# A change to a kernel

A Trainium2 kernel in Tile. Each change is traced through the code before it is run; then its result is given, and at the end why.

## The inputs

From the reference program:

~~~python
kernel_name = 'mk_hybrid_d2_jaxref_r8_1fa5bc'
~~~

The reference program's inputs, by name, type and shape:

~~~text
L0_attn_a_x: float32 [32, 256, 128]
L0_attn_a_ln_gamma: float32 [128]
L0_attn_a_ln_beta: float32 [128]
L0_attn_a_in_w_f: float32 [512, 128]
L0_attn_a_conv_w_f: float32 [256, 1, 4]
L0_attn_a_conv_b_f: float32 [256]
L0_attn_a_xp_w_f: float32 [40, 256]
L0_attn_a_dtp_w_f: float32 [256, 8]
L0_attn_a_dtp_b_f: float32 [256]
L0_attn_a_A_log_f: float32 [256, 16]
L0_attn_a_D_f: float32 [256]
L0_attn_a_out_w_f: float32 [128, 256]
L0_attn_a_in_w_b: float32 [512, 128]
L0_attn_a_conv_w_b: float32 [256, 1, 4]
L0_attn_a_conv_b_b: float32 [256]
L0_attn_a_xp_w_b: float32 [40, 256]
L0_attn_a_dtp_w_b: float32 [256, 8]
L0_attn_a_dtp_b_b: float32 [256]
L0_attn_a_A_log_b: float32 [256, 16]
L0_attn_a_D_b: float32 [256]
L0_attn_a_out_w_b: float32 [128, 256]
L0_attn_a_proj_w: float32 [128, 256]
L0_attn_a_proj_b: float32 [128]
L0_attn_b_A: float32 [128, 128]
L0_attn_b_B: float32 [128, 128]
L0_attn_b_C: float32 [128, 128]
L0_attn_b_gamma: float32 [128]
L0_attn_b_beta: float32 [128]
L0_ffn_dw_kernel: float32 [128, 1, 3]
L0_ffn_dw_bias: float32 [128]
L0_ffn_pw_w: float32 [128, 128]
L0_ffn_pw_b: float32 [128]
L0_ffn_router_w: float32 [8, 128]
L0_ffn_router_b: float32 [8]
L0_ffn_expert_w: float32 [8, 128, 128]
L0_ffn_expert_b: float32 [8, 128]
L0_ffn_out_w: float32 [128, 128]
L0_ffn_out_b: float32 [128]
L0_ffn_norm_w: float32 [128]
L0_ffn_ff_down_w: float32 [32, 128]
L0_ffn_ff_down_b: float32 [32]
L0_ffn_ff_up_w: float32 [128, 32]
L0_ffn_ff_up_b: float32 [128]
L1_attn_a_qkv_w: float32 [128, 384]
L1_attn_a_qkv_b: float32 [384]
L1_attn_a_rq_w: float32 [128, 32]
L1_attn_a_rq_b: float32 [32]
L1_attn_a_rkv_w: float32 [128, 64]
L1_attn_a_rkv_b: float32 [64]
L1_attn_a_rout_w: float32 [32, 128]
L1_attn_a_rout_b: float32 [128]
L1_attn_a_out_w: float32 [128, 128]
L1_attn_a_out_b: float32 [128]
L1_attn_a_gl_w: float32 [8, 1]
L1_attn_a_gr_w: float32 [8, 1]
L1_attn_b_Wq: float32 [128, 128]
L1_attn_b_Wk: float32 [128, 128]
L1_attn_b_Wv: float32 [128, 128]
L1_attn_b_Wo: float32 [128, 128]
L1_ffn_ln_gamma: float32 [128]
L1_ffn_ln_beta: float32 [128]
L1_ffn_router_w: float32 [128, 8]
L1_ffn_gate_up_w: float32 [8, 128, 1024]
L1_ffn_down_w: float32 [8, 512, 128]
L1_ffn_shared_gate_up_w: float32 [128, 256]
L1_ffn_shared_down_w: float32 [128, 128]
~~~

## The kernel

This version passes the check below. Parts that the changes do not touch are left out, as marked.

~~~python
# ... lines 1 to 4 stand in the diff
import concourse.bacc as bacc
import concourse.bass as bass
import concourse.tile as tile
from concourse import mybir
from concourse._compat import with_exitstack
# ... lines 10 to 15 stand in the diff
PSUM = bass.MemoryType.PSUM
P = 128
B, L = 32, 256
NT = B * L
CH = 512
NCH = NT // CH
DI, DS, DTR, DCONV = 256, 16, 8, 4
E = 8
# ... lines 24 to 29 stand in the diff
    first: Any
    second: Any
    window: bool
    own: int
class Packed:
    def __init__(self):
        self.parts, self.at, self.n = [], {}, 0
    def add(self, name, a):
        a = np.asarray(a)
        a = a.reshape(a.shape[0], -1)
        self.parts.append(a)
        self.at[name] = (self.n, a.shape[0], a.shape[1])
        self.n += a.shape[1]
    def array(self, rows):
        out = np.zeros((rows, self.n), np.float32)
        for (start, r, w), a in zip(self.at.values(), self.parts):
            out[:r, start : start + w] = a
        return out
    def view(self, t, name):
        start, r, w = self.at[name]
        return t[0:r, start : start + w]
# ... lines 51 to 60 left out
def pack_inputs(i):
    mam, com, att, row, taps = (Packed() for _ in range(5))
# ... lines 63 to 114 left out
    att.add("rout_b", col(i[p + "rout_b"]))
    att.add("aout", i[p + "out_w"])
    att.add("aout_b", col(i[p + "out_b"]))
    for n in ("gl", "gr"):
        g = np.zeros((H, HD, H, HD), np.float32)
        for h in range(H):
            g[h, :, h, :] = i[p + n + "_w"]
        att.add(n, g.reshape(P, P))
    p = "L1_attn_b_"
    swap = np.arange(P) ^ 1
    for n in ("Wq", "Wk"):
        for x in range(2):
            att.add(f"{n}{x}", spaced(i[p + n].T, x))
            att.add(f"{n}s{x}", spaced(i[p + n][swap].T, x))
    att.add("Wv", i[p + "Wv"].T)
    att.add("Wo", i[p + "Wo"].T)
    p = "L1_ffn_"
    att.add("f1_g", col(i[p + "ln_gamma"]))
    att.add("f1_b", col(i[p + "ln_beta"]))
# ... lines 134 to 141 stand in the diff
    c.add("ident", np.eye(P, dtype=np.float32))
    c.add("center", np.eye(P, dtype=np.float32) - np.float32(1.0 / P))
    c.add("mean", np.full((P, 1), 1.0 / P, np.float32))
    c.add("mhalf", np.full((P, 8), -0.5, np.float32))
    c.add("states", (np.arange(P)[:, None] % 32 == np.arange(32)[None]).astype(np.float32))
    c1 = Packed()
    c1.add("rev", np.tile(np.arange(E, 0, -1, dtype=np.float32), (P, 4)))
    feat = np.arange(P)
    par = (feat[:, None] // 16) % 2 == np.arange(2)[None]
    c1.add("par", par.astype(np.float32))
    c1.add("ninth", (feat[:, None] % 16 == HD).astype(np.float32))
    for x in range(2):
        pk, dn = np.zeros((2, 8, 16, H, HD), np.float32)
        for h in range(8):
            pk[h, :HD, 8 * x + h, :] = np.eye(HD)
# ... lines 157 to 162 stand in the diff
        for j in range(2):
            h = 2 * pr + j
            rv[j * NLAT : (j + 1) * NLAT, pr, h * HD : (h + 1) * HD] = 1.0
    c1.add("rvmask", rv)
    half = HD // 2
    inv = np.float32(10000.0) ** (-np.arange(half, dtype=np.float32) * np.float32(2.0) / np.float32(HD))
    ang = (np.arange(L, dtype=np.float32)[:, None] * inv[None]).astype(np.float32)
    at = (feat % HD) // 2
    used = (feat % 16 < HD)[:, None]
    cos = np.cos(ang)[:, at].T * used
    sin = np.sin(ang)[:, at].T * np.where(feat % 2 == 0, -1.0, 1.0)[:, None] * used
    c1.add("cosq", cos * SCALE)
    c1.add("sinq", sin * SCALE)
    c1.add("cosk", cos)
    c1.add("sink", sin)
    q = np.arange(P)[:, None]
    k = np.arange(L)[None]
# ... lines 180 to 182 left out
    first = (k < q)[:, :P]
    window = (k < q1) & (k >= q1 - P) & (k >= 1)
    lat = np.arange(NLAT)[None]
    masks = np.concatenate(
        [
            np.eye(P),
            add_mask(first, 4),
# ... lines 190 to 195 left out
        axis=1,
    ).astype(ml_dtypes.bfloat16)
    return c, c1, masks
@with_exitstack
def hybrid_kernel(ctx: ExitStack, tc, x_d, out_d, d, packs):
    nc = tc.nc
    mam, com, att, row, tap, cst, cst1 = (packs[k] for k in ("mam", "com", "att", "row", "tap", "cst", "cst1"))
# ... lines 203 to 209 stand in the diff
        nc.sync.dma_start(xs[c], x_d[:, c * CH : (c + 1) * CH])
    nc.scalar.dma_start(row_t, d["row"].partition_broadcast(P))
    late_t = {}
# ... lines 213 to 219 stand in the diff
    ident = K("ident")
    def two(ap):
        return ap.rearrange("p (b t) -> p b t", b=2)
    def spread_rstd(pool, ps, sq, eps):
        vps = ps.tile([P, CH], F32, tag="m", name="vps")
        for t in range(4):
            nc.tensor.matmul(vps[:, t : t + 1], sq[:, t * P : (t + 1) * P], K("mean"), start=True, stop=True)
        var = pool.tile([P, 4], F32, tag="ln_var", name="var")
        nc.vector.tensor_scalar_add(var, vps[:, 0:4], eps)
        rstd = pool.tile([P, 4], F32, tag="ln_rstd", name="rstd")
        nc.gpsimd.tensor_tensor(rstd, var, K("mhalf")[:, 0:4], ALU.pow)
        rb = ps.tile([P, CH], F32, tag="m", name="rb")
        for t in range(4):
            nc.tensor.matmul(
                rb[:, t * P : (t + 1) * P], rstd[:, t : t + 1].to_broadcast([P, P]), ident, start=True, stop=True
            )
        return rb
    def norm(pool, ps, src):
        cps = ps.tile([P, CH], F32, tag="m", name="cps")
        nc.tensor.matmul(cps, K("center"), src, start=True, stop=True)
        sq = pool.tile([P, CH], F32, tag="ln_sq", name="sq")
        nc.scalar.activation(sq, cps, AF.Square)
        xc = pool.tile([P, CH], F32, tag="ln_xc", name="xc")
        nc.scalar.copy(xc, cps)
        return xc, spread_rstd(pool, ps, sq, 1e-5)
    def layernorm_steps(pool, ps, src, out):
        cps = ps.tile([P, CH], F32, tag="m", name="cps")
        nc.tensor.matmul(cps, K("center"), src, start=True, stop=True)
        sq = pool.tile([P, CH], F32, tag="ln_sq", name="sq", bufs=1)
        nc.scalar.activation(sq, cps, AF.Square)
        xc = pool.tile([P, CH], F32, tag="ln_xc", name="xc", bufs=1)
        nc.scalar.copy(xc, cps)
        yield
        vps = ps.tile([P, CH], F32, tag="m", name="vps")
        for t in range(4):
            nc.tensor.matmul(vps[:, t : t + 1], sq[:, t * P : (t + 1) * P], K("mean"), start=True, stop=True)
        var = pool.tile([P, 4], F32, tag="ln_var", name="var")
        nc.vector.tensor_scalar_add(var, vps[:, 0:4], 1e-5)
        rstd = pool.tile([P, 4], F32, tag="ln_rstd", name="rstd")
        nc.gpsimd.tensor_tensor(rstd, var, K("mhalf")[:, 0:4], ALU.pow)
# ... lines 260 to 268 stand in the diff
        xc, rb = norm(pool, ps, src)
        nc.vector.tensor_mul(out, xc, rb)
    def pipeline(make, every, count=NCH):
        active, c, n = [], 0, 0
        while c < count or active:
            if c < count and n % every == 0:
                active.append(make(c))
                c += 1
            n += 1
            for g in list(active):
                if next(g, "end") == "end":
                    active.remove(g)
    with ExitStack() as ph:
# ... lines 282 to 288 stand in the diff
        with tc.tile_pool(name="mtap", bufs=1) as tp, tc.tile_pool(name="mprep", bufs=2, space=PSUM) as pp:
            tap_t = tp.tile([P, tap.n], F32, name="tap_t")
            nc.scalar.dma_start(tap_t, d["tap"].partition_broadcast(P))
            for k, s in enumerate("fb"):
                wconv[s] = wp.tile([P, DCONV, DI], F32, name="wconv" + s)
                at, _, w = tap.at[s]
                taps = tap_t[:, at : at + w].rearrange("p (j c) -> p j c", j=DCONV)
# ... lines 296 to 299 left out
                A[s] = wp.tile([P, 32], F32, name="A" + s)
                nc.vector.tensor_scalar_mul(A[s], ea, -1.0)
                wout[s] = wp.tile([P, 2, P], F32, name="wout" + s)
                skip[s] = wp.tile([P, 2, P], F32, name="skip" + s)
                pw = M("proj").rearrange("p (h o) -> p h o", h=2)[:, k, :]
                for h in range(2):
                    wps = pp.tile([P, CH], F32, tag="w", name="wps")
                    nc.tensor.matmul(wps[:, 0:P], M("out" + s)[:, h * P : (h + 1) * P], pw, start=True, stop=True)
                    nc.vector.tensor_copy(wout[s][:, h, :], wps[:, 0:P])
                    nc.vector.tensor_scalar_mul(skip[s][:, h, :], ident, M("D" + s)[:, h : h + 1])
        PAD = DCONV - 1
        NX = DTR + 2 * DS
        p2 = ph.enter_context(tc.tile_pool(name="m2", bufs=2))
        ps = ph.enter_context(tc.tile_pool(name="mps", bufs=2, space=PSUM))
# ... lines 314 to 321 left out
        def unit(k):
            c, s = k // 2, "fb"[k % 2]
            x, xnp = xs[c], xpad[c % 2]
            if s == "f":
                cps = ps.tile([P, CH], F32, tag="m", name="cps")
                nc.tensor.matmul(cps, K("center"), x, start=True, stop=True)
                sq = p2.tile([P, CH], F32, tag="ln_sq", name="sq", bufs=1)
                nc.scalar.activation(sq, cps, AF.Square)
                xc = p2.tile([P, CH], F32, tag="ln_xc", name="xc", bufs=1)
                nc.scalar.copy(xc, cps)
                yield
                vps = ps.tile([P, CH], F32, tag="m", name="vps")
                for t in range(4):
                    nc.tensor.matmul(vps[:, t : t + 1], sq[:, t * P : (t + 1) * P], K("mean"), start=True, stop=True)
                var = p2.tile([P, 8], F32, tag="ln_var", name="var")
                nc.vector.tensor_scalar_add(var[:, 0:4], vps[:, 0:4], 1e-5)
                nc.vector.tensor_scalar(var[:, 4:8], vps[:, 0:4], 1.0 + 1e-5, 1e-10, ALU.mult, ALU.add)
                rstd = p2.tile([P, 8], F32, tag="ln_rstd", name="rstd")
                nc.gpsimd.tensor_tensor(rstd, var, K("mhalf"), ALU.pow)
                yield
                rb = ps.tile([P, CH], F32, tag="m", name="rb")
                for t in range(4):
                    nc.tensor.transpose(rb[:, t * P : (t + 1) * P], rstd[:, t : t + 1].to_broadcast([P, P]), ident)
                xin = p2.tile([P, CH], F32, tag="xin", name="xin", bufs=1)
# ... lines 346 to 348 left out
                rb = ps.tile([P, CH], F32, tag="m", name="rb")
# ... lines 350 to 353 left out
                xg = p2.tile([P, CH], F32, tag="xin", name="xg", bufs=1)
# ... lines 355 to 362 left out
            for h in range(2):
                ips = ps.tile([P, CH], F32, tag="m", name="ips")
                for j in range(DCONV):
                    at = j if s == "f" else 2 * PAD - j
# ... lines 367 to 389 left out
            for h in range(2):
                tps = ps.tile([P, CH], F32, tag="m", name="tps")
                nc.tensor.matmul(tps, M("dtp" + s)[:, h * P : (h + 1) * P], xdbl[0:DTR, :], start=True, stop=True)
                bias = M("dtp_b" + s)[:, h : h + 1]
# ... lines 394 to 403 left out
            for h in range(2):
                lg = p2.tile([P, CH], F32, tag=f"lg{h}", name="lg", bufs=1)
# ... lines 406 to 440 left out
                    t = p2.tile([P, 4, CH], F32, tag="wide" + n, name="wide" + n)
# ... lines 442 to 445 left out
            wide = [load(0)]
            for _ in range(8):
                yield
            for h in range(2):
# ... lines 450 to 452 left out
                yps = ps.tile([P, CH], F32, tag="y", name="yps")
                nc.tensor.matmul(yps, skip[s][:, h, :], act[:, h, :], start=True, stop=False, skip_group_check=True)
                for g in range(4):
                    prods = []
                    for k in range(4):
                        dA = ps.tile([P, CH], F32, tag="dA", name="dA")
                        at = 16 * h + 4 * g + k
# ... lines 460 to 476 left out
                    for k in range(4):
                        nc.tensor.matmul(
                            yps[32 * k : 32 * k + 32, :],
                            K("states"),
# ... lines 481 to 488 left out
                nc.vector.tensor_mul(yg, yps, gate[:, h, :])
                outs[s, h] = yg
            yield
            if s == "b":
                ops = ps.tile([P, CH], F32, tag="m", name="ops")
                for n, (q, h) in enumerate((q, h) for q in "fb" for h in range(2)):
                    nc.tensor.matmul(ops, wout[q][:, h, :], outs[q, h], start=(n == 0), stop=(n == 3))
                nc.vector.scalar_tensor_tensor(x, ops, M("proj_b"), x, ALU.add, ALU.add)
# ... lines 497 to 508 stand in the diff
    rqbs = late.tile([32, 1], F32, name="rqbs")
    with tc.tile_pool(name="prep", bufs=1, space=PSUM) as pp:
        for j in range(3):
            nc.vector.tensor_scalar_mul(pwf[:, j, :], W("pw"), W("dw")[:, j : j + 1])
# ... lines 513 to 516 left out
    def route(pool, ps, src, weight, bias):
        lps = ps.tile([P, CH], F32, tag="m", name="lps")
        for t in range(4):
            nc.tensor.matmul(
                lps[:, t * E : (t + 1) * E], src[:, t * P : (t + 1) * P], weight, start=True, stop=True
            )
        def new(tag, shape=(P, 4, E)):
            return pool.tile(list(shape), F32, tag="rt_" + tag, name="rt_" + tag)
        def wide(ap):
            return ap.unsqueeze(2).to_broadcast([P, 4, E])
        rev = K("rev").rearrange("p (t e) -> p t e", t=4)
        l3 = lps[:, 0 : 4 * E].rearrange("p (t e) -> p t e", t=4)
        lg = new("lg")
        if bias is None:
            nc.vector.tensor_copy(lg, l3)
        else:
            nc.vector.tensor_add(lg, l3, bias.unsqueeze(1).to_broadcast([P, 4, E]))
        def best(v, tag):
            top = new("top" + tag, (P, 4))
            nc.vector.tensor_reduce(top, v, AX.X, ALU.max)
            eq = new("eq" + tag)
            nc.vector.tensor_tensor(eq, v, wide(top), ALU.is_equal)
            nc.vector.tensor_mul(eq, eq, rev)
            first = new("first" + tag, (P, 4))
            nc.vector.tensor_reduce(first, eq, AX.X, ALU.max)
            one = new("one" + tag)
            nc.vector.tensor_tensor(one, eq, wide(first), ALU.is_equal)
            return top, one
        top1, one1 = best(lg, "1")
        rest = new("rest")
        nc.vector.scalar_tensor_tensor(rest, one1, -3.0e38, lg, ALU.mult, ALU.add)
        top2, one2 = best(rest, "2")
        gap = new("gap", (P, 4))
        nc.vector.tensor_sub(gap, top2, top1)
        th = new("th", (P, 4))
        nc.scalar.activation(th, gap, AF.Tanh, scale=0.5)
        w1, w2 = new("w1", (P, 4)), new("w2", (P, 4))
        nc.vector.tensor_scalar(w1, th, -0.5, 0.5, ALU.mult, ALU.add)
        nc.vector.tensor_scalar(w2, th, 0.5, 0.5, ALU.mult, ALU.add)
        nc.vector.tensor_mul(one1, one1, wide(w1))
        nc.vector.tensor_mul(one2, one2, wide(w2))
        rw = new("rw")
        nc.vector.tensor_add(rw, one1, one2)
        return rw
    def spread_weight(ps, rw, e, bufs):
        wps = ps.tile([P, CH], F32, tag="w", name="wps", bufs=bufs)
        for t in range(4):
            nc.tensor.matmul(
                wps[:, t * P : (t + 1) * P], rw[:, t, e : e + 1].to_broadcast([P, P]), ident, start=True, stop=True
            )
        return wps
    def l0_ffn():
        with ExitStack() as ph:
            p2 = ph.enter_context(tc.tile_pool(name="f0", bufs=2))
            p3 = ph.enter_context(tc.tile_pool(name="f0b", bufs=3))
            ps = ph.enter_context(tc.tile_pool(name="f0ps", bufs=2, space=PSUM))
            exp_w = W("exp_w").rearrange("p (e o) -> p e o", e=E)
            for c in range(NCH):
# ... lines 575 to 577 left out
                xin = xp[:, :, 2 : L + 2]
                xc, rb = norm(p2, ps, x)
                nc.vector.tensor_mul(xin, two(xc), two(rb))
                cps = ps.tile([P, CH], F32, tag="e", name="cps")
# ... lines 582 to 586 left out
                rw = route(p2, ps, x1, W("rt0"), R("rt0_b"))
                comb = p2.tile([P, CH], F32, tag="comb", name="comb")
                for e in range(E):
# ... lines 590 to 593 left out
                    wps = spread_weight(ps, rw, e, 2)
# ... lines 595 to 603 left out
                sq = p2.tile([P, CH], F32, tag="ln_sq", name="sq")
                nc.scalar.activation(sq, t, AF.Square)
                rr = spread_rstd(p2, ps, sq, 1e-6)
                hh = p2.tile([P, CH], F32, tag="hh", name="hh")
# ... lines 608 to 616 left out
    def rnn():
        with ExitStack() as ph:
            p1 = ph.enter_context(tc.tile_pool(name="r1", bufs=1))
            p2 = ph.enter_context(tc.tile_pool(name="r2", bufs=2))
            ps = ph.enter_context(tc.tile_pool(name="rps", bufs=2, space=PSUM))
            xin = p1.tile([P, B, L], F32, name="xin")
# ... lines 623 to 674 left out
    def attend(pools, qT, kT, kb, values, nms, masks, out):
        p2, p3, ps = pools
# ... lines 677 to 799 left out
        last = None
        for x in range(2):
# ... lines 802 to 817 left out
            last = (x, av, end_of(step), e1)
# ... lines 819 to 824 left out
        rden = p2.tile([P, CH], F32, tag="rden", name="rden", bufs=1)
# ... lines 826 to 832 left out
    def attention_buffers(pool):
        vbs, nms = [], []
        for n in range(8):
            v = pool.tile([P, H, 32], F32, name=f"vb{n}")
            nc.gpsimd.memset(v, 0.0)
            pair = v.rearrange("p (g i) f -> p g (i f)", i=2)
# ... lines 839 to 841 left out
        for n in range(4):
            m = pool.tile([P, 2 * P], F32, name=f"nm{n}")
            nc.gpsimd.memset(m, 0.0)
            nms.append(m)
        def of(c):
            k = 4 * (c % 2)
            return [vbs[k : k + 2], vbs[k + 2 : k + 4]], [nms[0:2], nms[2:4]]
        return of
    def project_values(ps, src, weight, bias, vb):
        for j in range(2):
            vps = ps.tile([P, CH], F32, tag="m", name="vps")
            nc.tensor.matmul(vps[:, 0:P], src[:, j * P : (j + 1) * P], weight, start=True, stop=True)
            flat = vb[j].rearrange("p h f -> p (h f)")
            diag = bass.AP(flat.tensor, flat.offset, [list(flat.ap[0]), [64, 8], [48, 2], [1, HD]])
            v3 = vps[:, 0:P].rearrange("p (g i f) -> p g i f", g=8, i=2)
            if bias is None:
                nc.vector.tensor_copy(diag, v3)
            else:
                nc.vector.tensor_add(diag, v3, bias.rearrange("p (g i f) -> p g i f", g=8, i=2))
    mo = P
# ... lines 862 to 868 stand in the diff
            p3 = ph.enter_context(tc.tile_pool(name="a3", bufs=2))
            ps = ph.enter_context(tc.tile_pool(name="aps", bufs=2, space=PSUM))
            buffers = attention_buffers(p1)
            bq, bk = p1.tile([P, 2], F32, name="bq"), p1.tile([P, 2], F32, name="bk")
            for y in range(2):
                nc.vector.tensor_scalar_mul(bq[:, y : y + 1], W(f"abq{y}"), SCALE)
                nc.vector.tensor_add(bk[:, y : y + 1], W(f"abk{y}"), K("ninth"))
            def latents(xin, lat):
                pool4 = p2.tile([P, 2 * NLAT], F32, tag="pool4", name="pool4")
                nc.vector.tensor_reduce(pool4, xin.rearrange("p (l f) -> p l f", f=4), AX.X, ALU.add)
                pool8 = p2.tile([P, 2, 2, NLAT], F32, tag="pool8", name="pool8")
                nc.gpsimd.tensor_copy(
                    pool8, pool4.rearrange("p (b l) -> p b l", b=2).unsqueeze(2).to_broadcast([P, 2, 2, NLAT])
                )
                rps = ps.tile([P, CH], F32, tag="m", name="rps")
                nc.tensor.matmul(rps[0:32, :], W("rq"), xin, start=True, stop=True)
                rq = p2.tile([32, CH], F32, tag="rq", name="rq", bufs=1)
                nc.scalar.activation(rq, rps[0:32, :], AF.Identity, bias=rqbs, scale=SCALE)
# ... lines 887 to 901 left out
                for b in range(2):
                    vps = ps.tile([P, CH], F32, tag="m", name="vps")
# ... lines 904 to 949 left out
                for b in range(2):
                    tps = ps.tile([P, 2, L], F32, tag="m", name="tps")
                    for j in range(2):
                        for a in range(2):
                            g = j * LH + 2 * a
                            nc.tensor.transpose(
                                tps[:, a, j * P : (j + 1) * P],
                                prs[b][:, g : g + 2, :].rearrange("p g l -> p (g l)"),
                                ident,
                            )
                    pt = p2.tile([P, 2, L], F32, tag="lpt", name="pt")
                    nc.scalar.copy(pt, tps)
                    pts.append(pt)
                    yield
                lps = ps.tile([P, CH], F32, tag="m", name="lps")
                for b in range(2):
                    for a in range(2):
                        nc.tensor.matmul(
                            lps[0:32, b * L : (b + 1) * L],
# ... lines 969 to 971 left out
                            stop=(a == 1),
                        )
                nc.scalar.copy(lat, lps[0:32, :])
                nc.gpsimd.memset(two(lat)[:, :, 0:4], 0.0)
# ... lines 976 to 982 stand in the diff
                    for n, full, bias in (("q", qT, bq), ("k", kT, bk)):
                        pps = ps.tile([P, CH], F32, tag="m", name="pps")
                        nc.tensor.matmul(pps, W(f"a{n}{y}"), xin, start=True, stop=True)
                        t = p2.tile([P, CH], F32, tag=f"{n}T{y}", name=f"{n}T{y}", bufs=2 if n == "q" else 3)
                        nc.scalar.activation(
                            t, pps, AF.Identity, bias=bias[:, y : y + 1], scale=SCALE if n == "q" else 1.0
                        )
                        full.append(t)
                        if n == "k":
                            kb.append(by_parity(p2, t, f"kb{y}", 1))
# ... lines 993 to 995 left out
                side = latents(xin, lat)
                vbs, nms = buffers(c)
                def values(b):
                    project_values(ps, xin[:, b * L : (b + 1) * L], W("wv"), R("bv"), vbs[b])
                    return vbs[b]
                for k, _ in enumerate(attend((p2, p3, ps), qT, kT, kb, values, nms, masks_a, local)):
# ... lines 1002 to 1004 left out
                for _ in side:
# ... lines 1006 to 1009 left out
                rem = p2.tile([P, CH], F32, tag="rem", name="rem", bufs=1)
                nc.scalar.activation(rem, rps, AF.Identity, bias=W("rout_b"))
                yield
# ... lines 1013 to 1019 stand in the diff
                nc.vector.tensor_scalar(gt, gt, 0.5, 0.5, ALU.mult, ALU.add)
                nc.vector.tensor_mul(gt, gt, local)
                nc.vector.tensor_add(gt, gt, rem)
                yield
                ops = ps.tile([P, CH], F32, tag="m", name="ops")
# ... lines 1025 to 1032 stand in the diff
            p3 = ph.enter_context(tc.tile_pool(name="c3", bufs=2))
            ps = ph.enter_context(tc.tile_pool(name="cps", bufs=2, space=PSUM))
# ... lines 1035 to 1041 stand in the diff
                    for n in "qk":
                        t = p2.tile([P, CH], F32, tag=f"rot{n}{y}", name=f"rot{n}{y}", bufs=2 if n == "q" else 3)
                        u = p2.tile([P, CH], F32, tag="rot2", name="u")
                        for w, tab, dst in ((f"W{n}{y}", "cos" + n, t), (f"W{n}s{y}", "sin" + n, u)):
                            rps = ps.tile([P, CH], F32, tag="m", name="rps")
                            nc.tensor.matmul(rps, W(w), xin, start=True, stop=True)
                            nc.vector.tensor_mul(two(dst), two(rps), K(tab).unsqueeze(1).to_broadcast([P, 2, L]))
                        if n == "q":
                            nc.gpsimd.tensor_add(t, t, u)
                        else:
                            nc.vector.scalar_tensor_tensor(t, u, K("ninth"), t, ALU.add, ALU.add)
                            kb.append(by_parity(p2, t, f"kb{y}", 1))
                        rot[n, y] = t
                        yield
                o = p2.tile([P, CH], F32, tag="o", name="o")
                vbs, nms = buffers(c)
                def values(b):
                    project_values(ps, xin[:, b * L : (b + 1) * L], W("Wv"), None, vbs[b])
                    return vbs[b]
                yield from attend(
                    (p2, p3, ps), *([rot[n, y] for y in range(2)] for n in "qk"), kb, values, nms, masks_b, o
                )
                ops = ps.tile([P, CH], F32, tag="m", name="ops")
# ... lines 1065 to 1128 stand in the diff
    cst, cst1, masks = shape_constants()
    arrays = {
        "x": np.ascontiguousarray(i["L0_attn_a_x"].reshape(NT, P).T),
        "mam": mam.array(P),
        "com": com.array(P),
        "att": att.array(P),
        "gu": gu,
        "dn": dn,
        "row": row.array(1),
# ... lines 1138 to 1140 left out
        "masks": np.ascontiguousarray(masks),
    }
    nc = bacc.Bacc("TRN2", target_bir_lowering=False, num_devices=1)
    d = {
        n: nc.dram_tensor(f"in_{n}", a.shape, BF16 if n == "masks" else F32, kind="ExternalInput").ap()
# ... lines 1146 to 1154 left out
~~~

## The check

Each version is built for the chip and then run in the instruction-level simulator with its race detector on. The run must end, and the outputs must be finite and agree with the reference within bounds. A version can fail by a data race, a semaphore race, a deadlock, NaN or inf, wrong values, a read of memory that it has not written, or a refusal by the build. The simulator fills memory that was never written with NaN and refuses most reads of bytes that still belong to an earlier tile. Tile gives a tile its slot at its first write; tiles of one tag take their slots in the order in which the code first writes them, while other ready work may be reordered; a deadlock over slots is found when the kernel is built.

## Change 1, to the kernel above

~~~diff
--- before.py
+++ after.py
@@ -1,4 +1,4 @@
-from contextlib import ExitStack
+from contextlib import ExitStack, nullcontext
 from typing import Any, NamedTuple
 import ml_dtypes
 import numpy as np
@@ -10,6 +10,8 @@
 from concourse.bass_utils import run_bass_kernel_spmd
 F32 = mybir.dt.float32
 BF16 = mybir.dt.bfloat16
+I32 = mybir.dt.int32
+U32 = mybir.dt.uint32
 AF = mybir.ActivationFunctionType
 ALU = mybir.AluOpType
 AX = mybir.AxisListType
@@ -24,6 +26,10 @@
 H, HD = 16, 8
 LH, NLAT = 4, 64
 FF = 512
+ROWS = NT
+BLK = 512
+NBLK = 2 * NT // BLK + E - 1
+SPARE = E * ROWS + (E - 1) * BLK
 NEG = -1.0e30
 SCALE = float(1.0 / np.sqrt(HD))
 class Masks(NamedTuple):
@@ -134,8 +140,8 @@
     att.add("rt1", i[p + "router_w"])
     att.add("sgu", i[p + "shared_gate_up_w"])
     att.add("sdn", i[p + "shared_down_w"])
-    gu = np.ascontiguousarray(i[p + "gate_up_w"].transpose(1, 0, 2))
-    dn = np.ascontiguousarray(i[p + "down_w"].reshape(E, FF // P, P, P).transpose(2, 0, 1, 3))
+    gu = np.ascontiguousarray(i[p + "gate_up_w"])
+    dn = np.ascontiguousarray(i[p + "down_w"].reshape(E, FF // P, P, P).transpose(0, 2, 1, 3))
     return mam, com, att, row, taps, gu, dn
 def shape_constants():
     c = Packed()
@@ -157,6 +163,12 @@
             dn[h, HD, 8 * x + h, :] = 1.0
         c1.add(f"pack{x}", pk.reshape(P, P))
         c1.add(f"den{x}", dn.reshape(P, P))
+    c1.add("earlier", (np.arange(P)[:, None] < np.arange(P)[None]).astype(np.float32))
+    c1.add("ones", np.ones((P, P), np.float32))
+    c1.add("region", np.tile(np.arange(E, dtype=np.float32) * ROWS, (P, 1)))
+    c1.add("filled", np.arange(0, NT, BLK, dtype=np.float32)[None])
+    c1.add("upto", (np.arange(E)[None] <= np.arange(E)[:, None]).astype(np.float32).reshape(1, -1))
+    c1.add("block", np.arange(NBLK, dtype=np.float32)[None])
     c1.add("lheads", (np.arange(32)[:, None] // HD == np.arange(LH)[None]).astype(np.float32))
     rv = np.zeros((P, 2, 32), np.float32)
     for pr in range(2):
@@ -203,7 +215,6 @@
     keep = ctx.enter_context(tc.tile_pool(name="keep", bufs=1))
     xs = [keep.tile([P, CH], F32, name=f"x{c}") for c in range(NCH)]
     cst_t = keep.tile([P, cst.n], F32, name="cst_t")
-    com_t = keep.tile([P, com.n], F32, name="com_t")
     row_t = keep.tile([P, row.n], F32, name="row_t")
     nc.sync.dma_start(cst_t, d["cst"])
     for c in range(NCH):
@@ -213,7 +224,7 @@
     def K(name):
         return cst.view(cst_t, name) if name in cst.at else cst1.view(late_t["cst1"], name)
     def W(name):
-        return com.view(com_t, name) if name in com.at else att.view(late_t["att"], name)
+        return com.view(late_t["com"], name) if name in com.at else att.view(late_t["att"], name)
     def R(name):
         s, _, w = row.at[name]
         return row_t[:, s : s + w]
@@ -260,9 +271,7 @@
         yield
         rb = ps.tile([P, CH], F32, tag="m", name="rb")
         for t in range(4):
-            nc.tensor.matmul(
-                rb[:, t * P : (t + 1) * P], rstd[:, t : t + 1].to_broadcast([P, P]), ident, start=True, stop=True
-            )
+            nc.tensor.transpose(rb[:, t * P : (t + 1) * P], rstd[:, t : t + 1].to_broadcast([P, P]), ident)
         nc.vector.tensor_mul(out, xc, rb)
         yield
     def layernorm(pool, ps, src, out):
@@ -282,7 +291,6 @@
         wp = ph.enter_context(tc.tile_pool(name="mw", bufs=1))
         mam_t = wp.tile([P, mam.n], F32, name="mam_t")
         nc.scalar.dma_start(mam_t, d["mam"])
-        nc.gpsimd.dma_start(com_t, d["com"])
         def M(name):
             return mam.view(mam_t, name)
         wconv, wout, A, skip = {}, {}, {}, {}
@@ -497,12 +505,26 @@
                 yield
         pipeline(unit, 16, 2 * NCH)
     late = ctx.enter_context(tc.tile_pool(name="late", bufs=1))
+    routes = ctx.enter_context(tc.tile_pool(name="routes", bufs=1))
+    rows_pool = ctx.enter_context(tc.tile_pool(name="rows", bufs=1, space=bass.MemoryType.DRAM))
+    rows_in = rows_pool.tile([SPARE, P], F32, name="rows_in")
+    rows_out = rows_pool.tile([SPARE, P], F32, name="rows_out")
     late_t["cst1"] = late.tile([P, cst1.n], F32, name="cst1_t")
     late_t["att"] = late.tile([P, att.n], F32, name="att_t")
     mask_t = late.tile([P, d["masks"].shape[1]], BF16, name="mask_t")
     nc.sync.dma_start(late_t["cst1"], d["cst1"])
     nc.sync.dma_start(late_t["att"], d["att"])
     nc.sync.dma_start(mask_t, d["masks"])
+    early = ctx.enter_context(ExitStack())
+    ep = early.enter_context(tc.tile_pool(name="early", bufs=1))
+    late_t["com"] = ep.tile([P, com.n], F32, name="com_t")
+    nc.scalar.dma_start(late_t["com"], d["com"])
+    n = SPARE // 15
+    zero = ep.tile([P, n], F32, name="zero")
+    nc.gpsimd.memset(zero, 0.0)
+    for k in range(15):
+        for rows in (rows_in, rows_out):
+            nc.sync.dma_start(rows[k * n : (k + 1) * n, :].rearrange("(p r) f -> p (r f)", p=P), zero)
     identb = mask_t[:, 0:P]
     pwf = late.tile([P, 3, P], F32, name="pwf")
     pwb = late.tile([P, 1], F32, name="pwb")
@@ -862,7 +884,237 @@
     m_first, m_window, m_causal, m_lat = (mask_t[:, mo + n * 512 : mo + (n + 1) * 512] for n in range(4))
     masks_a = Masks(m_first, m_window, True, 0)
     masks_b = Masks(m_causal, mask_t[:, mo + 4 * 512 : mo + 5 * 512], False, 1)
-    def l1_attn_a():
+    def l1_ffn(n_ffn):
+        share = routes.tile([P, NCH, 8], F32, name="share")
+        slot = routes.tile([P, NCH, 8], U32, name="slot")
+        taken = routes.tile([P, E], F32, name="taken")
+        nc.vector.tensor_copy(taken, K("region"))
+        sent, stored = f"sent{n_ffn}", f"stored{n_ffn}"
+        written = {sent: [], stored: []}
+        def apart(i, group, reason):
+            tc.declare_no_dep(i.ins, group=group, reason=reason)
+            tc.add_to_no_dep_group(group, i.ins)
+            written[group].append(i)
+        def after_all(i, group):
+            data = mybir.DependencyInfo(mybir.DependencyClass.Sync, mybir.DependencyReason.DATA)
+            for w in written[group]:
+                tc.add_manual_dep(i.ins, w.ins.name, data, reason="it reads what any of them wrote")
+        def swiglu(g_ps, u_ps, s, hh):
+            nc.vector.tensor_scalar(s, g_ps, -10.0, 10.0, ALU.max, ALU.min)
+            nc.scalar.activation(s, s, AF.Silu)
+            nc.vector.tensor_mul(hh, s, u_ps)
+        def send(c, pool, ps):
+            x = xs[c]
+            def new(tag, shape=(P, 4, E)):
+                return pool.tile(list(shape), F32, tag="rt_" + tag, name="rt_" + tag, bufs=1)
+            def wide(ap):
+                return ap.unsqueeze(2).to_broadcast([P, 4, E])
+            rev = K("rev").rearrange("p (t e) -> p t e", t=4)
+            def best(v, tag):
+                top = new("top" + tag, (P, 4))
+                nc.vector.tensor_reduce(top, v, AX.X, ALU.max)
+                eq = new("eq" + tag)
+                nc.vector.tensor_tensor(eq, v, wide(top), ALU.is_equal)
+                nc.vector.tensor_mul(eq, eq, rev)
+                first = new("first" + tag, (P, 4))
+                nc.vector.tensor_reduce(first, eq, AX.X, ALU.max)
+                one = new("one" + tag)
+                nc.vector.tensor_tensor(one, eq, wide(first), ALU.is_equal)
+                return top, one
+            cps = ps.tile([P, CH], F32, tag="m", name="cps")
+            nc.tensor.matmul(cps, K("center"), x, start=True, stop=True)
+            sq = pool.tile([P, CH], F32, tag="rt_a", name="sq", bufs=1)
+            nc.scalar.activation(sq, cps, AF.Square)
+            xc = pool.tile([P, CH], F32, tag="rt_b", name="xc", bufs=1)
+            nc.scalar.copy(xc, cps)
+            yield
+            vps = ps.tile([P, CH], F32, tag="m", name="vps")
+            for t in range(4):
+                nc.tensor.matmul(vps[:, t : t + 1], sq[:, t * P : (t + 1) * P], K("mean"), start=True, stop=True)
+            var = new("var", (P, 4))
+            nc.vector.tensor_scalar(var, vps[:, 0:4], 1.0 + 1e-5, 1e-10, ALU.mult, ALU.add)
+            rstd = new("rstd", (P, 4))
+            nc.gpsimd.tensor_tensor(rstd, var, K("mhalf")[:, 0:4], ALU.pow)
+            yield
+            rb = ps.tile([P, CH], F32, tag="m", name="rb")
+            for t in range(4):
+                nc.tensor.transpose(rb[:, t * P : (t + 1) * P], rstd[:, t : t + 1].to_broadcast([P, P]), ident)
+            xn = pool.tile([P, CH], F32, tag="rt_a", name="xn", bufs=1)
+            nc.vector.scalar_tensor_tensor(xn, xc, W("f1_g"), rb, ALU.mult, ALU.mult)
+            nc.scalar.activation(xn, xn, AF.Identity, bias=W("f1_b"))
+            yield
+            lps = ps.tile([P, CH], F32, tag="m", name="lps")
+            for t in range(4):
+                nc.tensor.matmul(
+                    lps[:, t * E : (t + 1) * E], xn[:, t * P : (t + 1) * P], W("rt1"), start=True, stop=True
+                )
+            lg = new("lg")
+            nc.vector.tensor_copy(lg, lps[:, 0 : 4 * E].rearrange("p (t e) -> p t e", t=4))
+            tps = ps.tile([P, 4, P], F32, tag="m", name="tps")
+            for t in range(4):
+                nc.tensor.transpose(tps[:, t, :], xn[:, t * P : (t + 1) * P], ident)
+            xt = pool.tile([P, 4, P], F32, tag="rt_b", name="xt", bufs=1)
+            nc.scalar.copy(xt, tps)
+            yield
+            g_ps = ps.tile([P, CH], F32, tag="m", name="g_ps")
+            nc.tensor.matmul(g_ps, W("sgu")[:, 0:P], xn, start=True, stop=True)
+            u_ps = ps.tile([P, CH], F32, tag="m", name="u_ps")
+            nc.tensor.matmul(u_ps, W("sgu")[:, P : 2 * P], xn, start=True, stop=True)
+            hh = pool.tile([P, CH], F32, tag="rt_s", name="hh", bufs=1)
+            swiglu(g_ps, u_ps, hh, hh)
+            top1, one1 = best(lg, "1")
+            yield
+            acc = ps.tile([P, CH], F32, tag="m", name="acc")
+            nc.tensor.matmul(acc, W("sdn"), hh, start=True, stop=True)
+            nc.vector.tensor_add(x, x, acc)
+            rest = new("rest")
+            nc.vector.scalar_tensor_tensor(rest, one1, -3.0e38, lg, ALU.mult, ALU.add)
+            top2, one2 = best(rest, "2")
+            gap = new("gap", (P, 4))
+            nc.vector.tensor_sub(gap, top2, top1)
+            th = new("th", (P, 4))
+            nc.scalar.activation(th, gap, AF.Tanh, scale=0.5)
+            nc.vector.tensor_scalar(share[:, c, 0:4], th, -0.5, 0.5, ALU.mult, ALU.add)
+            nc.vector.tensor_scalar(share[:, c, 4:8], th, 0.5, 0.5, ALU.mult, ALU.add)
+            sel, pre = new("sel", (P, 5, E)), new("pre", (P, 5, E))
+            nc.gpsimd.memset(sel[:, 4, :], 0.0)
+            nc.gpsimd.memset(pre[:, 0, :], 0.0)
+            nc.vector.tensor_add(sel[:, 0:4, :], one1, one2)
+            for t in range(4):
+                nc.vector.tensor_add(pre[:, t + 1, :], pre[:, t, :], sel[:, t, :])
+            yield
+            nps = ps.tile([P, CH], F32, tag="m", name="nps")
+            nc.tensor.matmul(nps[:, 0 : 5 * E], K("earlier"), sel.rearrange("p t e -> p (t e)"), start=True, stop=False)
+            nc.tensor.matmul(nps[:, 0 : 5 * E], K("ones"), pre.rearrange("p t e -> p (t e)"), start=False, stop=True)
+            n3 = nps[:, 0 : 5 * E].rearrange("p (t e) -> p t e", t=5)
+            at = new("at")
+            nc.vector.tensor_add(at, n3[:, 0:4, :], taken.unsqueeze(1).to_broadcast([P, 4, E]))
+            nc.vector.tensor_add(taken, taken, n3[:, 4, :])
+            row = new("row", (P, 8))
+            for k, one in enumerate((one1, one2)):
+                nc.vector.tensor_mul(one, one, at)
+                nc.vector.tensor_reduce(row[:, 4 * k : 4 * k + 4], one, AX.X, ALU.add)
+            nc.vector.tensor_copy(slot[:, c, :], row)
+            yield
+            for t in range(4):
+                for k in range(2):
+                    i = nc.gpsimd.indirect_dma_start(
+                        rows_in[:, :],
+                        bass.IndirectOffsetOnAxis(ap=slot[:, c, 4 * k + t : 4 * k + t + 1], axis=0),
+                        xt[:, t, :],
+                        None,
+                    )
+                    apart(i, sent, "each pair of token and expert has a row of its own")
+            yield
+        def blocks():
+            with ExitStack() as ph:
+                p1 = ph.enter_context(tc.tile_pool(name="g1", bufs=1))
+                p2 = ph.enter_context(tc.tile_pool(name="g2", bufs=2))
+                p3 = ph.enter_context(tc.tile_pool(name="g3", bufs=3))
+                ps = ph.enter_context(tc.tile_pool(name="gps", bufs=2, space=PSUM))
+                def line(name, n):
+                    return p1.tile([1, n], F32, name=name)
+                count, nb, cum, eb, done = line("count", E), line("nb", E), line("cum", E), line("eb", NBLK), line("done", NBLK)
+                big = line("big", max(E * NBLK, E * NT // BLK))
+                nc.vector.tensor_sub(count, taken[0:1, :], K("region")[0:1, :])
+                def table(rows, cols):
+                    return big[:, 0 : rows * cols].rearrange("p (a b) -> p a b", a=rows)
+                def down(ap, cols):
+                    return ap.unsqueeze(2).to_broadcast([1, ap.shape[1], cols])
+                def across(ap, rows):
+                    return ap.unsqueeze(1).to_broadcast([1, rows, ap.shape[1]])
+                t = table(E, NT // BLK)
+                nc.vector.tensor_tensor(t, down(count, NT // BLK), across(K("filled"), E), ALU.is_gt)
+                nc.vector.tensor_reduce(nb, t, AX.X, ALU.add)
+                t = table(E, E)
+                nc.vector.tensor_mul(t, across(nb, E), K("upto").rearrange("p (a b) -> p a b", a=E))
+                nc.vector.tensor_reduce(cum, t, AX.X, ALU.add)
+                t = table(NBLK, E)
+                nc.vector.tensor_tensor(t, down(K("block"), E), across(cum, NBLK), ALU.is_ge)
+                nc.vector.tensor_reduce(eb, t, AX.X, ALU.add)
+                nc.vector.tensor_mul(t, t, across(nb, NBLK))
+                nc.vector.tensor_reduce(done, t, AX.X, ALU.add)
+                nc.vector.tensor_sub(done, K("block"), done)
+                nc.vector.tensor_scalar_mul(done, done, float(BLK))
+                first = p1.tile([1, NBLK], I32, name="first")
+                nc.vector.scalar_tensor_tensor(done, eb, float(ROWS), done, ALU.mult, ALU.add)
+                nc.vector.tensor_copy(first, done)
+                which = p1.tile([1, NBLK], I32, name="which")
+                nc.vector.tensor_scalar_min(eb, eb, float(E - 1))
+                nc.vector.tensor_copy(which, eb)
+                loaded = []
+                def block(n):
+                    with tc.issue_after(loaded[-1].ins) if loaded else nullcontext():
+                        e = nc.sync.value_load(which[0:1, n : n + 1], min_val=0, max_val=E - 1)
+                        r = nc.sync.value_load(first[0:1, n : n + 1], min_val=0, max_val=SPARE - BLK)
+                    gu = p3.tile([P, 2 * FF], F32, tag="gu", name="gu")
+                    nc.sync.dma_start(gu.unsqueeze(1), d["gu"][bass.ds(e, 1), :, :].rearrange("e p f -> p e f"))
+                    dn = p3.tile([P, FF // P, P], F32, tag="dn", name="dn")
+                    nc.sync.dma_start(
+                        dn.rearrange("p k o -> p (k o)").unsqueeze(1),
+                        d["dn"][bass.ds(e, 1), :, :, :].rearrange("e p k o -> p e (k o)"),
+                    )
+                    xr = p3.tile([P, 4, P], F32, tag="xr", name="xr")
+                    loaded.append(nc.sync.dma_start(xr, rows_in[bass.ds(r, BLK), :].rearrange("(t p) f -> p t f", p=P)))
+                    after_all(loaded[-1], sent)
+                    yield
+                    yield
+                    xps = ps.tile([P, CH], F32, tag="m", name="xps")
+                    for t in range(4):
+                        nc.tensor.transpose(xps[:, t * P : (t + 1) * P], xr[:, t, :], ident)
+                    xb = p2.tile([P, CH], F32, tag="xb", name="xb")
+                    nc.scalar.copy(xb, xps)
+                    yield
+                    hh = p2.tile([P, FF // P, CH], F32, tag="hh", name="hh")
+                    for k in range(FF // P):
+                        g_ps = ps.tile([P, CH], F32, tag="g", name="g_ps")
+                        nc.tensor.matmul(g_ps, gu[:, k * P : (k + 1) * P], xb, start=True, stop=True)
+                        u_ps = ps.tile([P, CH], F32, tag="u", name="u_ps")
+                        nc.tensor.matmul(u_ps, gu[:, FF + k * P : FF + (k + 1) * P], xb, start=True, stop=True)
+                        s = p3.tile([P, CH], F32, tag="s", name="s")
+                        swiglu(g_ps, u_ps, s, hh[:, k, :])
+                        yield
+                    yield
+                    yps = ps.tile([P, 4, P], F32, tag="y", name="yps")
+                    for t in range(4):
+                        for k in range(FF // P):
+                            nc.tensor.matmul(
+                                yps[:, t, :],
+                                hh[:, k, t * P : (t + 1) * P],
+                                dn[:, k, :],
+                                start=(k == 0),
+                                stop=(k == FF // P - 1),
+                            )
+                    y = p2.tile([P, 4, P], F32, tag="y", name="y")
+                    nc.vector.tensor_copy(y, yps)
+                    i = nc.sync.dma_start(rows_out[bass.ds(r, BLK), :].rearrange("(t p) f -> p t f", p=P), y)
+                    apart(i, stored, "blocks stand on rows of their own")
+                    yield
+                pipeline(block, 4, NBLK)
+        def fetch(c, pool, ps, at_once, bufs):
+            x = xs[c]
+            ys = pool.tile([P, 8, P], F32, tag="ys", name="ys", bufs=bufs)
+            for k in range(8):
+                i = nc.gpsimd.indirect_dma_start(
+                    ys[:, k, :],
+                    None,
+                    rows_out[:, :],
+                    bass.IndirectOffsetOnAxis(ap=slot[:, c, k : k + 1], axis=0),
+                )
+                after_all(i, stored)
+                if k % at_once == at_once - 1:
+                    yield
+            for _ in range(3):
+                yield
+            nc.vector.tensor_mul(ys, ys, share[:, c, :].unsqueeze(2).to_broadcast([P, 8, P]))
+            nc.vector.tensor_add(ys[:, 0:4, :], ys[:, 0:4, :], ys[:, 4:8, :])
+            tps = ps.tile([P, CH], F32, tag="m", name="tps")
+            for t in range(4):
+                nc.tensor.transpose(tps[:, t * P : (t + 1) * P], ys[:, t, :], ident)
+            nc.vector.tensor_add(x, x, tps)
+            yield
+        return send, blocks, fetch
+    def l1_attn_a(send):
         with ExitStack() as ph:
             p1 = ph.enter_context(tc.tile_pool(name="a1", bufs=1))
             p2 = ph.enter_context(tc.tile_pool(name="a2", bufs=2))
@@ -976,7 +1228,7 @@
                 yield
             def chunk(c):
                 x = xs[c]
-                xin = p2.tile([P, CH], F32, tag="xin", name="xin", bufs=3)
+                xin = p2.tile([P, CH], F32, tag="xin", name="xin", bufs=2)
                 yield from layernorm_steps(p2, ps, x, xin)
                 qT, kT, kb = [], [], []
                 for y in range(2):
@@ -1013,7 +1265,7 @@
                 gps = ps.tile([P, CH], F32, tag="m", name="gps")
                 nc.tensor.matmul(gps, W("gl"), local, start=True, stop=False)
                 nc.tensor.matmul(gps, W("gr"), rem, start=False, stop=True)
-                gt = p2.tile([P, CH], F32, tag="gt", name="gt", bufs=1)
+                gt = p2.tile([P, CH], F32, tag="rden", name="gt", bufs=1)
                 nc.scalar.activation(gt, gps, AF.Tanh, scale=0.5)
                 nc.gpsimd.tensor_sub(local, local, rem)
                 yield
@@ -1025,8 +1277,9 @@
                 nc.tensor.matmul(ops, W("aout"), gt, start=True, stop=True)
                 nc.vector.scalar_tensor_tensor(x, ops, W("aout_b"), x, ALU.add, ALU.add)
                 yield
+                yield from send(c, p2, ps)
             pipeline(chunk, 16)
-    def l1_attn_b():
+    def l1_attn_b(fetch, send):
         with ExitStack() as ph:
             p1 = ph.enter_context(tc.tile_pool(name="c1", bufs=1))
             p2 = ph.enter_context(tc.tile_pool(name="c2", bufs=2))
@@ -1035,7 +1288,8 @@
             buffers = attention_buffers(p1)
             def chunk(c):
                 x = xs[c]
-                xin = p2.tile([P, CH], F32, tag="xin", name="xin", bufs=3)
+                yield from fetch(c, p2, ps, 2, 2)
+                xin = p2.tile([P, CH], F32, tag="xin", name="xin", bufs=2)
                 yield from layernorm_steps(p2, ps, x, xin)
                 rot, kb = {}, []
                 for y in range(2):
@@ -1065,64 +1319,23 @@
                 nc.tensor.matmul(ops, W("Wo"), o, start=True, stop=True)
                 nc.vector.tensor_add(x, x, ops)
                 yield
+                yield from send(c, p2, ps)
             pipeline(chunk, 16)
-    def l1_ffn(last):
-        with ExitStack() as ph:
-            p2 = ph.enter_context(tc.tile_pool(name="g2", bufs=2))
-            p3 = ph.enter_context(tc.tile_pool(name="g3", bufs=3))
-            ps = ph.enter_context(tc.tile_pool(name="gps", bufs=2, space=PSUM))
-            wp = ph.enter_context(tc.tile_pool(name="gw", bufs=1))
-            gu, dn = [], []
-            for e in range(E):
-                gu.append(wp.tile([P, 2 * FF], F32, name=f"gu{e}"))
-                dn.append(wp.tile([P, FF // P, P], F32, name=f"dn{e}"))
-                nc.sync.dma_start(gu[e], d["gu"][:, e, :])
-                nc.sync.dma_start(dn[e], d["dn"][:, e, :, :])
-            for c in range(NCH):
-                x = xs[c]
-                xin = p2.tile([P, CH], F32, tag="xin", name="xin")
-                layernorm(p2, ps, x, xin)
-                xc, rb = norm(p2, ps, xin)
-                xn = p2.tile([P, CH], F32, tag="xn", name="xn")
-                nc.vector.scalar_tensor_tensor(xn, xc, W("f1_g"), rb, ALU.mult, ALU.mult)
-                nc.vector.tensor_scalar_add(xn, xn, W("f1_b"))
-                rw = route(p2, ps, xn, W("rt1"), None)
-                acc = ps.tile([P, CH], F32, tag="acc", name="acc", bufs=1)
-                def block(wg, wu, wd, xu, start, stop):
-                    g_ps = ps.tile([P, CH], F32, tag="g", name="g_ps")
-                    nc.tensor.matmul(g_ps, wg, xn, start=True, stop=True)
-                    u_ps = ps.tile([P, CH], F32, tag="u", name="u_ps")
-                    nc.tensor.matmul(u_ps, wu, xu, start=True, stop=True)
-                    s = p3.tile([P, CH], F32, tag="s", name="s")
-                    nc.vector.tensor_scalar(s, g_ps, -10.0, 10.0, ALU.max, ALU.min)
-                    nc.scalar.activation(s, s, AF.Silu)
-                    hh = p3.tile([P, CH], F32, tag="hh", name="hh")
-                    nc.vector.tensor_mul(hh, s, u_ps)
-                    nc.tensor.matmul(acc, wd, hh, start=start, stop=stop)
-                block(W("sgu")[:, 0:P], W("sgu")[:, P : 2 * P], W("sdn"), xn, True, False)
-                for e in range(E):
-                    wps = spread_weight(ps, rw, e, 1)
-                    xu = p2.tile([P, CH], F32, tag="xu", name="xu")
-                    nc.vector.tensor_mul(xu, xn, wps)
-                    for k in range(FF // P):
-                        block(
-                            gu[e][:, k * P : (k + 1) * P],
-                            gu[e][:, FF + k * P : FF + (k + 1) * P],
-                            dn[e][:, k, :],
-                            xu,
-                            False,
-                            e == E - 1 and k == FF // P - 1,
-                        )
-                nc.vector.tensor_add(x, x, acc)
-                if last:
-                    nc.sync.dma_start(out_d[:, c * CH : (c + 1) * CH], x)
     l0_ffn()
     rnn()
     l0_ffn()
-    l1_attn_a()
-    l1_ffn(False)
-    l1_attn_b()
-    l1_ffn(True)
+    early.close()
+    send0, blocks0, fetch0 = l1_ffn(0)
+    send1, blocks1, fetch1 = l1_ffn(1)
+    l1_attn_a(send0)
+    blocks0()
+    l1_attn_b(fetch0, send1)
+    blocks1()
+    with tc.tile_pool(name="last", bufs=3) as p, tc.tile_pool(name="lastps", bufs=2, space=PSUM) as ps:
+        def leave(c):
+            yield from fetch1(c, p, ps, 8, 3)
+            nc.sync.dma_start(out_d[:, c * CH : (c + 1) * CH], xs[c])
+        pipeline(leave, 1)
 def kernel(**inputs):
     i = {k: np.asarray(v) for k, v in inputs.items()}
     mam, com, att, row, tap, gu, dn = pack_inputs(i)
~~~

### Trace

1. The hunks, in order.
- Imports gain `nullcontext`, and `I32` and `U32` are named.
- Constants: `ROWS = 8192`, `BLK = 512`, `NBLK = 2*8192//512 + 7 = 39`, `SPARE = 8*8192 + 7*512 = 69120`.
- `gu` and `dn` become expert-major in DRAM.
- `c1` gains `earlier`, `ones`, `region`, `filled`, `upto`, `block`.
- `com_t` leaves `keep` and becomes a tile of pool `early`, reached through `late_t["com"]`.
- `layernorm_steps` uses `transpose` in place of a matmul with the identity.
- Pools `routes` (bufs=1) and `rows` (DRAM) are new; `rows_in` and `rows_out` are zeroed by 15 DMAs each.
- `l1_ffn` becomes a factory with `share`, `slot`, `taken` and the functions `send`, `blocks`, `fetch`.
- In the attention phases, `xin` goes to 2 buffers, `gt` moves to tag `rden`, and `send` and `fetch` join the chunks.
- The tail calls `l1_ffn` twice, then the phases, then a `last` pipeline writes `out_d`.

2. `com`. The load `nc.scalar.dma_start(late_t["com"], d["com"])` comes before `pwf` reads `W("pw")` and before `l0_ffn` and `rnn`. `early.close()` follows the last `l0_ffn`. Names used later, such as `f1_g`, `rt1`, `sgu`, `aout` and `gl`, are added to `att`, so they resolve to `late_t["att"]`. The printed Mamba lines use `M` and `K`. No late reader of `com` appears.

3. Zeroing. `n = 69120 // 15 = 4608`. Each DMA covers 4608 rows of 128, which is 128 partitions by 36 rows by 128, or 4608 elements per partition. `zero` is [128, 4608]. The last trip ends at 15*4608 = 69120, so every row is covered.

4. `rb` by transpose. Column t of `rstd`, broadcast to [128,128] and transposed, puts the value of token j in column j of every row. The former matmul with `ident` gave the same. Types are fp32 on both sides, and each output is 128 columns inside one 2 KiB bank. Each write completes its own group, so clearing the bits of earlier columns costs no accumulated sum.

5. Counting in `send`. `nps` holds 40 columns. The first matmul has `start=True` and the second `start=False`, on the same region. For t in 0..3, `earlier` counts lower partitions of tile t, and `ones` times `pre[t]` counts the earlier tiles. For t=4, `sel[4]=0` and `pre[4]` is the total. `at` then adds `taken`, which starts at e*8192. A token's two experts differ, so every pair has its own row. Both memsets write the parts that the vector lines do not.

6. The block tables. `count > 0, 512, ...` over 16 columns gives the ceiling number of blocks. `upto` gives inclusive sums; `eb` counts the experts finished, and `done` first their blocks, then the blocks past them. Block 38, when all 39 are not needed, has `eb = 8`. Total real blocks are at least 32, so `done` is at most 6 and `first` is at most 65536 + 3072 = 68608 = `SPARE - BLK`. The bound holds. `big` has 8*39 = 312 elements, enough for 8*16 too.

7. PSUM in `blocks`: tags m, g, u, y at two buffers of one bank each, 8 banks. That fits exactly. `last` uses one tag.

8. Which slots do `share`, `slot` and `taken` get? They are created by `routes.tile([P, NCH, 8], F32, name="share")` and its two siblings, with no `tag`. The passing code keeps `vb{n}` and `x{c}` alive together in pools of one buffer per tag although each set is assigned through one expression, so a tile without a tag takes its tag from `name`. Within one call the three names differ. The tail, however, runs `l1_ffn(0)` and `l1_ffn(1)`, and the names carry no `n_ffn`, unlike `sent{n_ffn}`. With `bufs=1`, share0 and share1 use one slot, and the same holds for slot0/slot1 and taken0/taken1.

9. Does `taken` block? taken0 is written first and taken1's copy comes right after it. taken1 must wait for the release of taken0, whose last reader is `nc.vector.tensor_sub(count, taken[0:1, :], ...)` in `blocks0`. Nothing before `send1` needs taken1, and other ready work may pass the waiting copy. If so, this pair resolves after `blocks0`.

10. Does `share` block? share0's last reader is in `fetch0(15)`: `nc.vector.tensor_mul(ys, ys, share[:, c, :]...)`. share1's first writer is in `send1(0)`: `nc.vector.tensor_scalar(share[:, c, 0:4], th, ...)`. Both stand in the pipeline of `l1_attn_b`. The same holds for slot0, read by `fetch0(15)`'s gathers, and slot1, written by `nc.vector.tensor_copy(slot[:, c, :], row)` in `send1(0)`. So `send1(0)` can pass those lines only after chunk 15 has fetched.

11. Can chunk 15's fetch run ahead of it? Chunks enter every 16 ticks, so the code writes `send1(0)` long before `fetch0(15)` unless a chunk takes 240 ticks or more. Part of `attend` is left out, so that count cannot be formed from the printed lines. The resources limit it in any case: `xin` has 2 buffers, `ys` has 2, and each is allotted in code order. `fetch0(15)` needs a `ys` slot freed by chunk 13, whose release needs its own `tps` of tag `m`.

12. Follow the blocked side. `rt_row` has one buffer: row(0) is held, unread by the slot copy. So row(1) cannot be written, and one1(1), which its reduce would read, stays held. `rt_one1` has one buffer, so one1(2) is not written, `sel(2)` is not computed, and `nps(2)`, a tile of tag `m`, gets no first write. Tiles of tag `m` are first written in code order, so all later `m` tiles stop. The `tps` of late fetches are among them, so their `ys` slots never come free and `fetch0(15)` cannot read share0.

13. Does a very long chunk escape? Even if all fetches were written earlier, `ys` and `xin` would have to serve many active chunks; with two buffers of `xin` per pool, chunk lifetimes of that length are not what the pipeline is built for. The cycle is therefore: share1 and slot1 wait for share0 and slot0, those wait for `fetch0(15)`, that waits for `m` tiles behind `nps(2)`, and that waits for slot1.

14. Remaining places. `gt` on tag `rden` with one buffer follows `rden` of its own chunk; `rden`'s later readers are left out. `fetch` orders itself after every store by `after_all`, and block loads after every scatter. In the second layer the scatters are exempt only within `sent1`, so they stay ordered with the loads of `blocks0`. The space of the attention phases cannot be totalled, because their tiles are partly left out.

15. Weighing. Indices, counts, bounds and PSUM all close. The fault that remains is the one-slot `routes` pool holding two layers' `share` and `slot` whose lives overlap in `l1_attn_b`. It depends on no data and is met when slots are assigned, at build. The forecast is a deadlock over slots.

Verdict before the run: it deadlocks (chance of passing: 8 in 100).

### Result

The version deadlocked.

~~~text
DeadlockException: Deadlock detected!
Tile share_21522 (needed by I-35154, InstTensorScalarPtr from kernel.py::977) is waiting for a slot of tag 'share' (without tag= or offset=, a tile's tag is its name) of pool 'routes' (bufs=1); all of that tag's slots are held by share_21518.
Tile rt_sel_36210 (needed by I-36212, InstMemset from kernel.py::980) is waiting for a slot of tag 'rt_sel' (without tag= or offset=, a tile's tag is its name) of pool 'c2' (bufs=1); all of that tag's slots are held by rt_sel_35683.
Tile rt_pre_36211 (needed by I-36213, InstMemset from kernel.py::981) is waiting for a slot of tag 'rt_pre' (without tag= or offset=, a tile's tag is its name) of pool 'c2' (bufs=1); all of that tag's slots are held by rt_pre_35684.
Tile slot_21523 (needed by I-35214, InstTensorCopy from kernel.py::997) is waiting for a slot of tag 'slot' (without tag= or offset=, a tile's tag is its name) of pool 'routes' (bufs=1); all of that tag's slots are held by slot_21519.
Tile ys_36567 (needed by I-36570, InstDMACopy from kernel.py::1098) is waiting for a slot of tag 'ys' (without tag= or offset=, a tile's tag is its name) of pool 'c2' (bufs=2); all of that tag's slots are held by ys_35513, ys_36040.
Tile xc_35493 (needed by I-35494, InstTensorCopy from kernel.py::929) is waiting for a slot of tag 'rt_b' of pool 'c2' (bufs=1); all of that tag's slots are held by xt_35064.
Tile s_36031 (needed by I-36033, InstMatmult from kernel.py::681) is waiting for a slot of tag 's' (without tag= or offset=, a tile's tag is its name) of pool 'cps' (bufs=3); all of that tag's slots are held by s_36006, s_36007, s_36030.
If the tiles on a line above must be live at the same time, raise bufs= for their tag or give some of them another tag.
  line 1363, in kernel: with tile.TileContext(nc) as tc:
~~~

## Trying a fix

Steps 8, 10 and 12 found it: share_21522 and slot_21523 wait for share_21518 and slot_21519 in 'routes' (bufs=1); the other lines follow. Each layer needs its own slots. Two buffers in that pool supply them, and cover `taken`, which has the same slip.

~~~diff
--- before.py
+++ after.py
@@ -506,5 +506,5 @@
         pipeline(unit, 16, 2 * NCH)
     late = ctx.enter_context(tc.tile_pool(name="late", bufs=1))
-    routes = ctx.enter_context(tc.tile_pool(name="routes", bufs=1))
+    routes = ctx.enter_context(tc.tile_pool(name="routes", bufs=2))
     rows_pool = ctx.enter_context(tc.tile_pool(name="rows", bufs=1, space=bass.MemoryType.DRAM))
     rows_in = rows_pool.tile([SPARE, P], F32, name="rows_in")
~~~

With two slots per tag, `send1(0)` writes its own share and slot while `fetch0` still reads the first layer's, so the cycle opens. The cost is 512 + 512 + 32 = 1056 bytes per partition, small, though the attention phases' space cannot be totalled. What the deadlock may have hidden is a later fault: the two `xin` buffers of `l1_attn_b`, or the dynamic row transfers in the race detector. A pass is more likely than not. Chance of passing: 80 in 100.

The patched version passed the check.

The run confirms that a second buffer per tag in `routes` opens the cycle; the patched version was not run on a chip. It cures the fault for the check, adds no order and keeps the whole change, for 1056 bytes per partition. The names `share`, `slot` and `taken` could carry `n_ffn` instead. The message names no `taken`, so no run shows that it needed the second buffer; step 9 gives the reason that it need not. The try also names step 12 among the steps that found the fault, but that step's path does not hold, as said below.

## Why change 1 failed

By the message's rule, a tile without `tag=` or `offset=` takes its tag from its name, so two calls of one function that give the same names compete for the same slots of a pool that outlives both. Before the change, `l1_ffn` opened its pools in its own `ExitStack` and closed them before the next call, so the two layers' tiles never met. The change adds `share`, `slot` and `taken`, puts them into `routes` and joins both layers in `l1_attn_b`.

On a chip. The build stops while the instructions are being ordered, so no program exists and nothing reaches a chip.

The trace in hindsight. Steps 8 and 10 decided it: one slot per name, with overlapping lives of `share` and `slot`.

Step 12 is false on the path. "row(1) cannot be written" as the first block is wrong: chunk 1 stops earlier, at `xc`, because `xt` of chunk 0 still holds `rt_b` until its scatters can run. Nor does `one1(1)` stay held: it is computed from `xc` by way of `xn` and `lg`, so it is never written. Its `nps(2)` as the tile that stops tag `m` is therefore wrong too, and step 13 repeats it; likely `cps` and `rb` of chunk 1 hold both slots, since their readers `xc` and `xn` cannot run. `sel(2)` does wait, as the message shows.

The counts recompute: 39, 69120, 4608, 68608, 312 and 8 banks. Step 11 met left-out lines of `attend`, and step 13 guessed at chunk length; the result settles both. The space and `rden` doubts of step 14 are settled by the patched version, which passed.

To carry over. When a function that creates untagged one-buffer tiles under fixed names in an SBUF or PSUM pool that outlives the call is called twice, the second call's first write of such a tile waits for the first call's last use of it, read or write. Check whether that use can be reached while the write waits. If that use depends on work that is held up behind the write, as in the pipeline here, each call needs a slot of its own: a name or tag per call, or a second buffer. If it does not, as with `taken`, the wait ends by itself.
